# A change to a kernel

A Trainium2 kernel in raw Bass. Each change is traced through the code before it is run; then its result is given, and at the end why.

## The inputs

From the reference program:

~~~python
kernel_name = 'mk_gnn_preln_d4_gnn_r32_9f4384'
~~~

The reference program's inputs, by name, type and shape:

~~~text
x: float32 [3125, 128]
src: int32 [50000]
dst: int32 [50000]
edge_attr_128: float32 [50000, 128]
L0_gnn_W1: float32 [128, 128]
L0_gnn_b1: float32 [128]
L0_gnn_W2: float32 [128, 128]
L0_gnn_b2: float32 [128]
L1_gnn_w_node: float32 [128, 128]
L1_gnn_b_node: float32 [128]
L1_gnn_w_edge: float32 [128, 128]
L1_gnn_b_edge: float32 [128]
L1_gnn_ln_n_scale: float32 [128]
L1_gnn_ln_n_offset: float32 [128]
L1_gnn_ln_e_scale: float32 [128]
L1_gnn_ln_e_offset: float32 [128]
L1_gnn_msg_w1: float32 [3, 384, 256]
L1_gnn_msg_b1: float32 [3, 256]
L1_gnn_msg_w2: float32 [3, 256, 128]
L1_gnn_msg_b2: float32 [3, 128]
L1_gnn_upd_w: float32 [3, 256, 128]
L1_gnn_upd_b: float32 [3, 128]
L1_gnn_ln_scale: float32 [3, 128]
L1_gnn_ln_offset: float32 [3, 128]
L2_gnn_W: float32 [1, 128]
L3_gnn_W1: float32 [128, 128]
L3_gnn_b1: float32 [128]
L3_gnn_W2: float32 [128, 128]
L3_gnn_b2: float32 [128]
~~~

## The kernel

This version passes the check below. Parts that the changes do not touch are left out, as marked.

~~~python
from contextlib import ExitStack
import concourse.bass as bass
from concourse import mybir
F32 = mybir.dt.float32
I32 = mybir.dt.int32
I16 = mybir.dt.int16
F32R = mybir.dt.float32r
BF16 = mybir.dt.bfloat16
ALU = mybir.AluOpType
ACT = mybir.ActivationFunctionType
AX = mybir.AxisListType
N, E, D = 3125, 50000, 128
R = 125
W = N // R
NP = N + 128 - R
T = E // R
G = 256
MAX_GROUPS = E // G + W
# ... lines 19 to 23 left out
CHUNK = 500
U = 5
NC = W // U
class Index:
    def __init__(self, x, scale=1, offset=0):
        self.x, self.scale, self.offset = x, scale, offset
# ... lines 30 to 36 left out
    def value(self):
# ... lines 38 to 42 left out
def at_least(eng, sem, index):
    if index.x is not None or index.offset > 0:
        eng.wait_ge(sem, index.value)
class Chain:
    def __init__(self, eng, sem):
        self.eng, self.sem, self.n, self.i, self.per, self.k = eng, sem, 0, None, 0, 0
    def loop(self, i, per):
        self.i, self.per, self.k = i, per, 0
    def end(self, trips):
        assert self.k == self.per, (self.k, self.per)
        self.n += self.per * trips
        self.i = None
# ... lines 55 to 73 left out
class Part:
# ... lines 75 to 80 left out
    def sb(self, name, shape, dt=F32):
        return self.own.enter_context(self.nc.sbuf_tensor(f"{self.name}_{name}", shape, dt))
    def ps(self, name, shape, dt=F32):
        return self.own.enter_context(self.nc.psum_tensor(f"{self.name}_{name}", shape, dt))
    def sem(self, name):
        return self.ctx.semaphore(f"{self.name}_{name}")
    def block(self):
        return self.own.enter_context(self.nc.Block())
# ... lines 89 to 93 left out
        block = p.block()
# ... lines 95 to 116 left out
        def sb(name, shape, dt=F32, ctx=ctx):
            return ctx.enter_context(nc.sbuf_tensor(name, shape, dt))
        self.ident, self.ident16 = sb("ident", [128, 128]), sb("ident16", [128, 128], BF16)
# ... lines 120 to 126 left out
        self.deg, self.dinv = sb("deg", [128, W, -(-NP // CHUNK)]), sb("dinv", [R, W])
# ... lines 128 to 130 left out
        self.tot, self.before = sb("tot", [R, W], F32, sorting), sb("before", [R, W], F32, sorting)
        self.node0, self.clamped, self.early = (sb(n, [128, 2], F32, sorting) for n in ("node0", "clamped", "early"))
        self.row_idx = sb("row_idx", [128, 2], I32, sorting)
def sort_edges(nc, ctx, K, src, dst):
    A = (128, GROUPS - 128)
    with Part(nc, "sort", ctx) as p:
# ... lines 137 to 140 left out
        cnt, cnt_i, end, groups, begin = (p.sb("cnt", [128, W]), p.sb("cnt_i", [128, W], I32), p.sb("end", [128, W]),
# ... lines 142 to 144 left out
        past, part = p.sb("past", [128, W]), p.sb("part", [128, W])
        g_col, wins, jump, begins = (p.sb(n, [128, 2]) for n in ("g_col", "wins", "jump", "begins"))
        ps_before, ps_cnt, ps_flag, ps_row = (p.ps(n, [128, 512]) for n in ("ps_before", "ps_cnt", "ps_flag", "ps_row"))
        loaded, summed, tots, flagged, placed, rowed, chain = (
            p.sem(n) for n in ("loaded", "summed", "tots", "flagged", "placed", "rowed", "chain"))
        nexts = p.sem("nexts")
        block = p.block()
# ... lines 152 to 170 left out
        def _(dve):
# ... lines 172 to 187 left out
            with dve.Fori(0, W) as v:
                link.loop(v, 1)
                link(nc.vector.tensor_scalar(mask[:, :], K.win[:, :], K.iota_f[0:R, bass.ds(v, 1)], 0.0, ALU.is_equal, ALU.add,
                                             accum_out=K.tot[:, bass.ds(v, 1)]))
# ... lines 192 to 226 left out
def reorder_edges(nc, ctx, K, src, dst, attr, by_window):
    B = 8
    s_src, s_dst, s_attr = by_window
    with Part(nc, "reorder", ctx) as p:
# ... lines 231 to 236 left out
        loaded, chain, begun = p.sem("loaded"), p.sem("chain"), p.sem("begun")
# ... lines 238 to 240 left out
        block = p.block()
# ... lines 242 to 245 left out
        def _(sp):
            with sp.If(unsorted(sp)):
# ... lines 248 to 251 left out
                with sp.Fori(1, T // (2 * B)) as i:
                    for h in range(2):
                        sp.wait_ge(scattered[h], i * (48 * B))
                        sp.dma_start(raws[h][:, :, :], raw[:, bass.ds(i * (2 * B) + h * B, B), :]).then_inc(rows_in[h], 16)
# ... lines 256 to 281 left out
        def _(pool):
            with pool.If(unsorted(pool)):
                with pool.Fori(0, T // (2 * B)) as i:
                    for h in range(2):
                        pool.wait_ge(rows_in[h], i * 16 + 16)
                        pool.sem_inc(begun, 1)
                        pool.wait_ge(staged[h], i * 3 + 3)
                        pool.sem_inc(begun, 1)
# ... lines 290 to 295 left out
def read_slots(nc, ctx, K, given, by_window, rel_rows, x_in):
    A = (128, GROUPS - 128)
    with Part(nc, "slots", ctx) as p:
        both = [p.sb(f"both{a}", [128, 2, G], I32) for a in range(2)]
# ... lines 300 to 302 left out
        ps = p.ps("ps", [128, 4, 512])
        chain = p.sem("chain")
        gathered, ready, turned, stored, xin = (p.sem(n) for n in ("gathered", "ready", "turned", "stored", "xin"))
        block = p.block()
# ... lines 307 to 328 left out
        def _(dve):
# ... lines 330 to 341 left out
            dve.wait_ge(turned, 1)
# ... lines 343 to 349 left out
        def _(pe):
# ... lines 351 to 356 left out
            last.then_inc(turned, 1)
def count_edges(nc, ctx, K, a_dram):
    NB = -(-NP // CHUNK)
    with Part(nc, "count", ctx) as p:
        oh_s, oh_r = p.sb("oh_s", [128, 4, NP], BF16), p.sb("oh_r", [128, 4, 128], BF16)
        a_sb = [p.sb(f"a_sb{u}", [128, NP], BF16) for u in range(2)]
        ps = p.ps("ps", [128, NB, 512])
        ready, used, counted = (p.sem(n) for n in ("ready", "used", "counted"))
        stored = [p.sem(f"stored{u}") for u in range(2)]
        taken = [p.sem(f"taken{c}") for c in range(NB)]
        block = p.block()
# ... lines 368 to 381 left out
        def _(pe):
            def tile(t, first, last, w):
# ... lines 384 to 392 left out
                if last:
                    pe.wait_ge(counted, w * NB + NB)
                    pe.sem_inc(used, 1)
                else:
                    ins.then_inc(used, 1)
            pe.sem_inc(used, 4)
# ... lines 399 to 407 left out
        def _(act):
            def window(w, u, n):
                act.wait_ge(stored[u], n * 16 + 16)
                for c in range(NB):
                    n = min(CHUNK, NP - c * CHUNK)
                    act.wait_ge(counted, w * NB + (c + 1))
                    nc.scalar.activation(a_sb[u][:, c * CHUNK:c * CHUNK + n], ps[:, c, 0:n], ACT.Copy,
                                         accum_out=K.deg[:, bass.ds(w, 1), c]).then_inc(taken[c], 1)
                for c in range(NB):
                    act.wait_ge(taken[c], w + 2)
                act.dma_start(a_dram[bass.ds(w, 1), :, :].rearrange("a p n -> p (a n)"), a_sb[u][:, :]).then_inc(stored[u], 16)
            for u in range(2):
                act.sem_inc(stored[u], 16)
            for c in range(NB):
                act.sem_inc(taken[c], 1)
# ... lines 423 to 428 left out
def pipeline(eng, count, stages):
    leads = [lead for lead, _ in stages]
    begin, end = 4 - min(leads), count - max(leads)
    rounds = (end - begin) // 4
    def peeled(c):
        for lead, f in stages:
            if 0 <= c + lead < count:
                f(Index(None, offset=c + lead), (c + lead) % 4, Index(None, offset=(c + lead) // 4))
    for c in range(-max(leads), begin):
        peeled(c)
    with eng.Fori(0, rounds) as i:
        for j in range(4):
            for lead, f in stages:
                first = begin + j + lead
                f(Index(i, 4, first), first % 4, Index(i, 1, first // 4))
    for c in range(begin + 4 * rounds, count - min(leads)):
        peeled(c)
def encode_edges(nc, ctx, K, attr, attr_by_window, w_edge, b_edge, edges):
    B = 4
    CHUNKS = TILES // B
    with Part(nc, "encode", ctx) as p:
        wt, bias = p.sb("wt", [D, D]), p.sb("bias", [1, B, D])
        bias_h, bias_l, ones = p.sb("bias_h", [1, B * D], F32R), p.sb("bias_l", [1, B * D], F32R), p.sb("ones", [1, 128], F32R)
        two, four = range(2), range(4)
# ... lines 453 to 456 left out
        both = [p.sb(f"both{m}", [128, B, 2, D], F32R) for m in four]
# ... lines 458 to 463 left out
        consts, powered, turned, copied, lin, gelued, moments, rooted, norm_done, back, high_ready, low_ready = (
            p.sem(n) for n in ("consts", "powered", "turned", "copied", "lin", "gelued", "moments",
                               "rooted", "norm_done", "back", "high_ready", "low_ready"))
        begun, chain, bias_split = p.sem("begun"), p.sem("chain"), p.sem("bias_split")
        raw_in = [p.sem(f"raw_in{m}") for m in four]
        stored = [p.sem(f"stored{m}") for m in four]
        block = p.block()
        @block.sync
        def _(sp):
            sp.dma_start(wt[:, :], w_edge).then_inc(consts, 16)
            for b in range(B):
                sp.dma_start(bias[:, b, :], b_edge.rearrange("(a n) -> a n", a=1)).then_inc(consts, 16)
            def loads(table):
                def load(c, m, n):
                    at_least(sp, turned, c - 3)
                    for k in range(B // 2):
                        first = sp.value_load(K.first_of[0:1, bass.ds((c * (B // 2) + k).value, 1)], min_val=0, max_val=E - G)
                        sp.dma_start(raw[m][:, 2 * k:2 * k + 2, :],
                                     table[bass.ds(first, G), :].rearrange("(t l) d -> l t d", l=128)).then_inc(raw_in[m], 16)
# ... lines 483 to 495 left out
        def _(pe):
            def transpose_in(c, m, n):
# ... lines 498 to 502 left out
                ins.then_inc(turned, 1)
            def linear(c, m, n):
# ... lines 505 to 510 left out
                for k in range(B):
                    ins = nc.tensor.matmul(ps_lin[b][:, k, :], raw_t[b][:, k, :], wt[:, :], start=False, stop=k == B - 1,
                                           skip_group_check=True)
# ... lines 514 to 525 left out
        def _(act):
            def copy_in(c, m, n):
# ... lines 528 to 530 left out
                nc.scalar.copy(raw_t[b][:, :, :], ps_in[b][:, :, :]).then_inc(copied, 1)
# ... lines 532 to 536 left out
            def copy_high(c, m, n):
# ... lines 538 to 540 left out
                nc.scalar.copy(both[m][:, :, 0, :], ps_out[b][:, :, :]).then_inc(high_ready, 1)
# ... lines 542 to 552 left out
        def _(dve):
            def take_moments(c, m, n):
# ... lines 555 to 558 left out
                ins.then_inc(chain, 1)
                at_least(dve, chain, c * 2 + 1)
                dve.sem_inc(begun, 1)
                for k in range(B):
                    ins = nc.vector.bn_aggr(mv[b][:, k, :], stats[b][:, k, :])
                ins.then_inc(chain, 1)
# ... lines 565 to 586 left out
def norm_moments(nc, ctx, K, name, x):
    with Part(nc, name, ctx) as p:
        stats, half, var, tmp = p.sb("stats", [R, W, 6]), p.sb("half", [R, W]), p.sb("var", [R, W]), p.sb("tmp", [R, W])
        ready, rooted, chain = p.sem("ready"), p.sem("rooted"), p.sem("chain")
        block = p.block()
# ... lines 592 to 617 left out
def project(nc, ctx, K, name, x, weights, width, finish, norm=False, relu=False, loads=(), extra=None, extra_sb=None):
    def banks(n):
        return [range(a, min(a + n, U)) for a in range(0, U, n)]
    with Part(nc, name, ctx) as p:
        tiles = [p.sb(f"rows{u}", [R, D]) for u in range(U)]
        turned_sb = p.sb("turned", [D, U, 128])
        more = [p.sb(f"more{u}", [D, R]) for u in range(U)] if extra is not None else None
        per_t, per_o = 4, 512 // width
        ps_t = p.ps("ps_t", [128, len(banks(per_t)) * per_t, 128])
        ps_o = p.ps("ps_o", [128, len(banks(per_o)) * per_o, width])
        loaded, staged, turned, copied, product, done = (p.sem(n) for n in ("loaded", "staged", "turned", "copied", "product", "done"))
        link_sem = p.sem("link")
        work = finish(p)
        block = p.block()
# ... lines 632 to 638 left out
        def _(dve):
# ... lines 640 to 642 left out
            dve.sem_inc(done, U)
            with dve.Fori(0, NC) as i:
                link.loop(i, U * work.links)
                for u in range(U):
                    w = i * U + u
                    dve.wait_ge(turned, w + 1)
# ... lines 649 to 657 left out
                for bank in banks(per_o):
                    dve.wait_ge(product, i * U + (bank[-1] + U + 1))
                    for u in bank:
                        work(nc, link, i * U + u, ps_o[0:R, u, :]).then_inc(done, 1)
            link.end(NC)
        @block.tensor
        def _(pe):
            pe.sem_inc(turned, U)
            pe.sem_inc(product, U)
            if loads:
                pe.wait_ge(loaded, 16 * len(loads))
            with pe.Fori(0, NC) as i:
                for bank in banks(per_t):
                    pe.wait_ge(staged, i * U + (bank[-1] + 1))
                    for u in bank:
                        ins = nc.tensor.transpose(ps_t[:, u, 0:R], tiles[u][:, :], K.ident[0:R, 0:R])
                    ins.then_inc(turned, len(bank))
                for bank in banks(per_o):
                    pe.wait_ge(copied, i * U + (bank[-1] + 1))
                    pe.wait_ge(done, i * U + (bank[-1] + 1))
                    for u in bank:
                        ins = nc.tensor.matmul(ps_o[0:R, u, :], turned_sb[:, u, 0:R], weights, start=True, stop=extra is None)
                        if extra is not None:
                            ins = nc.tensor.matmul(ps_o[0:R, u, :], more[u][:, :], extra, start=False, stop=True)
                    ins.then_inc(product, len(bank))
        @block.scalar
        def _(act):
            with act.Fori(0, NC) as i:
                for bank in banks(per_t):
                    act.wait_ge(turned, i * U + (bank[-1] + U + 1))
                    act.wait_ge(product, i * U + (bank[-1] + 1))
                    b = slice(bank[0], bank[-1] + 1)
                    nc.scalar.activation(turned_sb[:, b, 0:R], ps_t[:, b, 0:R], ACT.Relu if relu else ACT.Copy).then_inc(copied, len(bank))
class Finish:
    def __init__(self, links, f):
        self.links, self.f = links, f
    def __call__(self, nc, link, w, product):
        return self.f(nc, link, w, product)
def at(t, w):
    return t[:, bass.ds(w, 1), :].rearrange("p a d -> p (a d)")
# ... lines 698 to 717 stand in the diff
            link(nc.vector.tensor_copy(parts[:, :, 0, :], g[:, :, :]))
            link(nc.vector.tensor_tensor(rest[:, :, :], g[:, :, :], parts[:, :, 0, :], ALU.subtract))
            link(nc.vector.tensor_copy(parts[:, :, 1, :], rest[:, :, :]))
# ... lines 721 to 809 stand in the diff
        ready, rooted, chain = p.sem("ready"), p.sem("rooted"), p.sem("chain")
        block = p.block()
        @block.vector
        def _(dve):
            link = Chain(dve, chain)
            link(nc.vector.tensor_reduce(deg[:, :], K.deg[0:R, :, :], AX.X, ALU.add))
            nc.vector.tensor_scalar(deg[:, :], deg[:, :], 1.0, None, ALU.add).then_inc(ready, 1)
            dve.wait_ge(rooted, 1)
            link(nc.vector.reciprocal(K.dinv[:, :], root[:, :]))
        @block.scalar
        def _(act):
            act.wait_ge(ready, 1)
            nc.scalar.activation(root[:, :], deg[:, :], ACT.Sqrt).then_inc(rooted, 1)
def norm_apply(nc, ctx, K, name, x, out, scale=None, offset=None, relu=False, add_to=None, gelu_first=False):
    with Part(nc, name, ctx) as p:
        if scale is not None:
            scale_sb, offset_sb = p.sb("scale", [128, D]), p.sb("offset", [128, D])
        loaded, chain = p.sem("loaded"), p.sem("chain")
        block = p.block()
        @block.sync
        def _(sp):
            if scale is not None:
                sp.dma_start(scale_sb[:, :], scale.partition_broadcast(128)).then_inc(loaded, 16)
                sp.dma_start(offset_sb[:, :], offset.partition_broadcast(128)).then_inc(loaded, 16)
                sp.wait_ge(loaded, 32)
        @block.vector
        def _(dve):
            link = Chain(dve, chain)
            with dve.Fori(0, NC) as i:
                link.loop(i, 1)
                for u in range(U):
                    w = i * U + u
                    last = nc.vector.tensor_scalar(at(out, w), at(x, w), K.mean[:, bass.ds(w, 1)], K.rstd[:, bass.ds(w, 1)],
                                                   ALU.subtract, ALU.mult)
                link(last)
            link.end(NC)
            if relu:
                link(nc.vector.tensor_scalar(out[:, :, :], out[:, :, :], 0.0, None, ALU.max))
            if scale is not None:
                dve.wait_ge(loaded, 32)
                link(nc.vector.tensor_tensor(out[:, :, :], out[:, :, :], scale_sb[0:R, :].unsqueeze(1).to_broadcast([R, W, D]), ALU.mult))
# ... lines 851 to 853 left out
def gelu_nodes(nc, ctx, K, t):
    with Part(nc, "gelu", ctx) as p:
        done = p.sem("done")
        block = p.block()
        @block.scalar
        def _(act):
            nc.scalar.activation(t[:, :, :], t[:, :, :], ACT.Gelu_apprx_tanh).then_inc(done, 1)
            act.wait_ge(done, 1)
def message_weights(nc, ctx, K, name, M, w1, b1, w2, b2, e_scale, e_offset):
    with Part(nc, name, ctx) as p:
# ... lines 864 to 867 left out
        ps = p.ps("ps", [128, 512])
        loaded, ready, done, chain = (p.sem(n) for n in ("loaded", "ready", "done", "chain"))
        block = p.block()
# ... lines 871 to 880 left out
        def _(dve):
# ... lines 882 to 886 left out
            nc.vector.tensor_scalar(of_b[:, :], K.ones[:, 0:R], of[:, 0:1], None, ALU.mult).then_inc(ready, 1)
            dve.wait_ge(done, 1)
            link(nc.vector.tensor_tensor(M.b_r[:, :], b1_sb[0:R, :], ps[0:R, 0:H], ALU.add))
        @block.tensor
        def _(pe):
            pe.wait_ge(loaded, 16 * len(loads))
            pe.wait_ge(ready, 1)
            nc.tensor.matmul(ps[0:R, 0:H], of_b[:, :], raw[:, :], start=True, stop=True).then_inc(done, 1)
# ... lines 895 to 897 left out
        block = p.block()
# ... lines 899 to 902 left out
def messages(nc, ctx, K, name, M, p_dram, edges, rel_rows):
    with Part(nc, name, ctx) as p:
        four, two = range(4), range(2)
# ... lines 906 to 916 left out
        ps_t = [p.ps(f"ps_t{h}", [128, 4, 128]) for h in two]
        ps2 = p.ps("ps2", [128, 2, 512])
        ps_a = [p.ps(f"ps_a{q}", [128, 512]) for q in two]
        oht_ready, oh_ready, added, biased, rest_ready, cleared = (
            p.sem(n) for n in ("oht_ready", "oh_ready", "added", "biased", "rest_ready", "cleared"))
        first, turned, second, summed, banked = (p.sem(n) for n in ("first", "turned", "second", "summed", "banked"))
        relu1, relu2, idx_ready = (p.sem(n) for n in ("relu1", "relu2", "idx_ready"))
        begun, ended = p.sem("begun"), p.sem("ended")
        rel_in = [p.sem(f"rel_in{m}") for m in four]
        e_in = [p.sem(f"e_in{m}") for m in four]
        gathered = [[p.sem(f"gathered{m}{h}") for h in two] for m in four]
        block = p.block()
        def steps(eng):
            total = eng.value_load(K.bases[0:1, W:W + 1], min_val=1, max_val=MAX_GROUPS)
            return ((total + 3) >> 2) << 2, (total + 3) >> 2
        def groups(eng, step):
            total = eng.value_load(K.bases[0:1, W:W + 1], min_val=1, max_val=MAX_GROUPS)
# ... lines 934 to 939 left out
        def _(sp):
            def load(g, m, waits):
                if waits:
                    at_least(sp, oht_ready, g - 3)
                sp.dma_start(rel_b[m][:, :], rel_rows[bass.ds(g.value, 1), :].to_broadcast([128, 256])).then_inc(rel_in[m], 16)
                if waits:
                    at_least(sp, first, g * 2 - 6)
                sp.dma_start(edge[m][:, :, :, :].rearrange("p t c l -> p (t c l)").bitcast(F32),
                             edges[:, bass.ds((g * 2).value, 2), :, :].rearrange("p t c l -> p (t c l)")).then_inc(e_in[m], 16)
# ... lines 949 to 955 left out
            sp.sem_inc(ended, 1)
        @block.gpsimd
        def _(pool):
            def gather(g, m, waits):
                nc.gpsimd.tensor_copy(idx[m][:, :], K.sender[:, bass.ds((g * 2).value, 2)]).then_inc(idx_ready, 1)
                at_least(pool, idx_ready, g + 1)
                if waits:
                    pool.sem_inc(begun, 1)
# ... lines 964 to 966 left out
            def step(g, k, turn):
                at_least(pool, added, g * 2 + 2)
                pool.sem_inc(begun, 1)
# ... lines 970 to 977 left out
            pool.sem_inc(begun, 1)
        @block.vector
        def _(dve):
# ... lines 981 to 989 left out
            def add(g, m, n, h, waits):
                at_least(dve, gathered[m][h], n * 16 + 16)
                at_least(dve, first, g * 2 + (h + 1))
                if waits:
                    at_least(dve, turned, g * 2 - 1 + h)
                nc.vector.tensor_tensor(hid[h][:, :], ps1[h][:, 0:H], got[m][:, h, :], ALU.add).then_inc(added, 1)
# ... lines 996 to 1000 left out
            def step(g, k, turn):
# ... lines 1002 to 1008 left out
                nc.vector.tensor_tensor(msg_b[:, :, :], ps2[:, :, 0:D], M.b2[:, :].unsqueeze(1).to_broadcast([128, 2, D]),
                                        ALU.add).then_inc(biased, 1)
# ... lines 1011 to 1020 left out
            dve.sem_inc(oh_ready, 2)
            dve.sem_inc(rest_ready, 1)
            dve.sem_inc(banked, 2)
            dve.sem_inc(biased, 1)
# ... lines 1025 to 1030 left out
            total, _ = steps(dve)
            w = dve.value_load(K.win_of[0:1, bass.ds(total, 1)], min_val=0, max_val=W - 1)
            dve.wait_ge(summed, total + 2)
            dve.wait_ge(banked, total + 2)
            nc.vector.tensor_tensor(M.agg[:, bass.ds(w * R, R)], M.agg[:, bass.ds(w * R, R)], ps_a[1][:, 0:R], ALU.add).then_inc(banked, 1)
        @block.tensor
        def _(pe):
            def products(g, q, m, n, h, w, waits):
# ... lines 1039 to 1048 left out
                nc.tensor.matmul(out, oh_t[q][0:R, h * 128:(h + 1) * 128], at(M.recv_h, w), start=False, stop=True).then_inc(first, 1)
            def turn_hidden(g, h, waits):
# ... lines 1051 to 1055 left out
                ins.then_inc(turned, 1)
# ... lines 1057 to 1063 left out
            def sums(q, m):
                for h in two:
                    for part in (msg_l[q], msg_h[q]):
                        ins = nc.tensor.matmul(ps_a[q][:, 0:R + 1], part[:, h, :], oh[m][:, h, :],
                                               start=(h == 0 and part is msg_l[q]), stop=(h == 1 and part is msg_h[q]))
                ins.then_inc(summed, 1)
            def step(g, k, turn):
                q = k % 2
                w = pe.value_load(K.win_of[0:1, bass.ds((g + 2).value, 1)], min_val=0, max_val=W - 1)
                products(g + 1, 1 - q, *nth(turn, k, 1), 0, w, True)
                turn_hidden(g, 1, True)
                message(g, 0)
                products(g + 1, 1 - q, *nth(turn, k, 1), 1, w, True)
                turn_hidden(g + 1, 0, True)
                message(g, 1)
                at_least(pe, banked, g + 1)
                at_least(pe, rest_ready, g + 1)
                at_least(pe, oh_ready, g * 2 + 2)
                sums(1 - q, (k + 3) % 4)
            pe.sem_inc(summed, 1)
            pe.sem_inc(second, 1)
            w = pe.value_load(K.win_of[0:1, 1:2], min_val=0, max_val=W - 1)
            for h in two:
                products(ZERO, 0, 0, ZERO, h, w, False)
            turn_hidden(ZERO, 0, False)
            groups(pe, step)
            total, _ = steps(pe)
            pe.wait_ge(banked, total + 1)
            pe.wait_ge(rest_ready, total + 1)
            pe.wait_ge(oh_ready, total * 2 + 2)
            sums(1, 3)
        @block.scalar
        def _(act):
            def relu_turned(g, h, waits):
                at_least(act, turned, g * 2 + (h + 1))
                if waits:
                    at_least(act, second, g * 2 + h)
                nc.scalar.activation(hid_t[h][:, :, :], ps_t[h][:, 0:2, :], ACT.Relu).then_inc(relu1, 1)
            def step(g, k, turn):
                q = k % 2
                relu_turned(g, 1, True)
                relu_turned(g + 1, 0, True)
                at_least(act, biased, g + 2)
                at_least(act, summed, g + 1)
                nc.scalar.activation(msg_h[q][:, :, :], msg_b[:, :, :], ACT.Relu).then_inc(relu2, 1)
# ... lines 1109 to 1142 stand in the diff
            sp.wait_ge(s_out, 1)
# ... lines 1144 to 1220 stand in the diff
        self.we_h, self.we_l = p.sb("we_h", [D, H], F32R), p.sb("we_l", [D, H], F32R)
        self.b2, self.b_r = p.sb("b2", [128, D]), p.sb("b_r", [R, H])
        self.send, self.recv = p.sb("send", [R, W, H]), [p.sb("recv", [R, H])]
        self.recv_h, self.recv_l = p.sb("recv_h", [R, W, H], F32R), p.sb("recv_l", [R, W, H], F32R)
        self.agg = p.sb("agg", [D, N])
def scaled_by_dinv(K, g):
    return lambda p: Finish(0, lambda nc, link, w, product: nc.vector.tensor_scalar(
        at(g, w), product, K.dinv[:, bass.ds(w, 1)], None, ALU.mult))
def plus_row(out, row):
    return lambda p: Finish(0, lambda nc, link, w, product: nc.vector.tensor_tensor(at(out, w), product, row[0:R, :], ALU.add))
def into_tables(M):
    def f(nc, link, w, product):
        link(nc.vector.tensor_tensor(M.recv[0][:, :], product[:, H:2 * H], M.b_r[:, :], ALU.add))
        link(nc.vector.tensor_copy(at(M.recv_h, w), M.recv[0][:, :]))
        link(nc.vector.tensor_tensor(at(M.recv_l, w), M.recv[0][:, :], at(M.recv_h, w).bitcast(F32), ALU.subtract))
        return nc.vector.tensor_copy(at(M.send, w), product[:, 0:H])
    return lambda p: Finish(3, f)
def turn_weights(nc, ctx, K, name, w, out):
    with Part(nc, name, ctx) as p:
        raw, ps = p.sb("raw", [D, D]), p.ps("ps", [128, 512])
        loaded, turned, copied = p.sem("loaded"), p.sem("turned"), p.sem("copied")
        block = p.block()
        @block.sync
        def _(sp):
            sp.dma_start(raw[:, :], w).then_inc(loaded, 16)
        @block.tensor
        def _(pe):
            pe.wait_ge(loaded, 16)
            nc.tensor.transpose(ps[:, 0:D], raw[:, :], K.ident[:, :]).then_inc(turned, 1)
        @block.vector
        def _(dve):
            dve.wait_ge(turned, 1)
            nc.vector.tensor_copy(out[:, :], ps[:, 0:D]).then_inc(copied, 1)
            dve.wait_ge(copied, 1)
# ... lines 1255 to 1257 left out
        block = p.block()
# ... lines 1259 to 1262 left out
def gcn(nc, ctx, K, name, at_dram, w1, b1, w2, b2, a_dram=None, turn=False):
    with Part(nc, name, ctx) as p:
        w_sb, g, hid = p.sb("w", [D, D]), p.sb("g", [R, W, D]), p.sb("hid", [R, W, D])
        norm_moments(nc, ctx, K, name + "_norm", K.x)
        for n, (w, b) in enumerate(((w1, b1), (w2, b2))):
# ... lines 1268 to 1271 left out
            spread(nc, ctx, K, f"{name}_spread{n}", g, b, K.x if n else hid, at_dram, a_dram=None if n else a_dram,
                   relu=not n, residual=K.x if n else None)
def bass_graph_layers(nc, io, out):
    by_window = (nc.dram_tensor("src_by_window", (E, 1), I32, kind="Internal").ap(),
                 nc.dram_tensor("dst_by_window", (E, 1), I32, kind="Internal").ap(),
                 nc.dram_tensor("attr_by_window", (E, D), F32, kind="Internal").ap())
    rel_rows = nc.dram_tensor("rel_rows", (GROUPS, G), F32, kind="Internal").ap()
    a_dram = nc.dram_tensor("a_rows", (W, 128, NP), BF16, kind="Internal").ap()
    at_dram = nc.dram_tensor("a_cols", (W, 128, W * 128), BF16, kind="Internal").ap()
# ... lines 1281 to 1283 left out
    with ExitStack() as kept:
        sorting = ExitStack()
        K = Kept(nc, kept, sorting)
# ... lines 1287 to 1298 left out
        with Part(nc, "l1", None) as p:
            M = Layer(p)
            n_sb, t_sb = p.sb("n", [R, W, D]), p.sb("t", [R, W, D])
            w_sb, w2_sb, b_sb = p.sb("w", [D, D]), p.sb("w_upd", [D, D]), p.sb("b", [128, D])
# ... lines 1303 to 1333 left out
def add_nodes(nc, ctx, K, n_sb):
    with Part(nc, "l1_out", ctx) as p:
        done = p.sem("done")
        block = p.block()
        @block.vector
        def _(dve):
            nc.vector.tensor_tensor(K.x[:, :, :], K.x[:, :, :], n_sb[:, :, :], ALU.add).then_inc(done, 1)
            dve.wait_ge(done, 1)
# ... lines 1342 to 1360 left out
~~~

## The check

Each version is built for the chip and then run in the instruction-level simulator with its race detector on. The run must end, and the outputs must be finite and agree with the reference within bounds. A version can fail by a data race, a semaphore race, a deadlock, NaN or inf, wrong values, a read of memory that it has not written, or a refusal by the build. The simulator fills memory that was never written with NaN and refuses most reads of bytes that still belong to an earlier tile.

## Change 1, to the kernel above

~~~diff
--- before.py
+++ after.py
@@ -698,20 +698,21 @@
 def spread(nc, ctx, K, name, g, bias, out, at_dram, a_dram=None, relu=False, residual=None):
     make = a_dram is not None
     with Part(nc, name, ctx) as p:
+        two, four = range(2), range(4)
         parts = p.sb("parts", [R, W, 3, D], BF16)
         rest = p.sb("rest", [R, W, D])
-        at_sb = [p.sb(f"at{u}", [128, W, 128], BF16) for u in range(2)]
-        a_sb = [p.sb(f"a{u}", [128, NP], BF16) for u in range(2)] if make else None
-        total = p.sb("total", [R, D])
+        at_sb = [p.sb(f"at{m}", [128, W, 128], BF16) for m in four]
+        a_sb = [p.sb(f"a{m}", [128, NP], BF16) for m in four] if make else None
+        total = [p.sb(f"total{b}", [R, D]) for b in two]
         bias_sb = p.sb("bias", [128, D])
-        ps = [p.ps(f"ps{u}", [128, 512]) for u in range(2)]
-        ps_t = [p.ps(f"ps_t{u}", [128, 8, 128], BF16) for u in range(4)] if make else None
-        biased, split, product, done, chain, turned, copied = (
-            p.sem(n) for n in ("biased", "split", "product", "done", "chain", "turned", "copied"))
-        a_in = [p.sem(f"a_in{u}") for u in range(2)]
-        at_out = [p.sem(f"at_out{u}") for u in range(2)]
-        block = p.block()
-        ROUNDS = [(r, min(8, W - 8 * r)) for r in range(4)]
+        ps = [p.ps(f"ps{b}", [128, 512]) for b in two]
+        ps_t = [p.ps(f"ps_t{r}", [128, 8, 128], BF16) for r in four] if make else None
+        biased, split, product, done, chain, added, turned, copied = (
+            p.sem(n) for n in ("biased", "split", "product", "done", "chain", "added", "turned", "copied"))
+        a_in = [p.sem(f"a_in{m}") for m in four]
+        at_out = [p.sem(f"at_out{m}") for m in four]
+        block = p.block()
+        ROUNDS = [(r, range(8 * r, min(8 * r + 8, W))) for r in four]
         @block.vector
         def _(dve):
             link = Chain(dve, chain)
@@ -721,89 +722,84 @@
             link(nc.vector.tensor_tensor(rest[:, :, :], rest[:, :, :], parts[:, :, 1, :], ALU.subtract))
             nc.vector.tensor_copy(parts[:, :, 2, :], rest[:, :, :]).then_inc(split, 1)
             dve.wait_ge(biased, 16)
-            dve.sem_inc(done, 1)
-            def window(w, u):
-                dve.wait_ge(product, w + 2)
-                link(nc.vector.tensor_reduce(total[:, :], ps[u][0:R, 0:3 * D].rearrange("p (c d) -> p d c", c=3), AX.X, ALU.add))
-                link(nc.vector.tensor_tensor(total[:, :], total[:, :], at(g, w), ALU.add))
-                ins = nc.vector.scalar_tensor_tensor(out=total[:, :] if relu or residual is not None else at(out, w),
-                                                     in0=total[:, :], scalar=K.dinv[:, bass.ds(w, 1)],
-                                                     in1=bias_sb[0:R, :], op0=ALU.mult, op1=ALU.add)
+            links = 2 + (relu or residual is not None)
+            def window(c, m, n):
+                b, w = m % 2, c.value
+                at_least(dve, product, c + 1)
+                at_least(dve, done, c - 1)
+                nc.vector.tensor_reduce(total[b][:, :], ps[b][0:R, 0:3 * D].rearrange("p (c d) -> p d c", c=3), AX.X, ALU.add).then_inc(added, 1)
+                at_least(dve, added, c * links + 1)
+                nc.vector.tensor_tensor(total[b][:, :], total[b][:, :], at(g, w), ALU.add).then_inc(added, 1)
+                at_least(dve, added, c * links + 2)
+                ins = nc.vector.scalar_tensor_tensor(out=at(out, w) if links == 2 else total[b][:, :], in0=total[b][:, :],
+                                                     scalar=K.dinv[:, bass.ds(w, 1)], in1=bias_sb[0:R, :], op0=ALU.mult, op1=ALU.add)
+                if links == 3:
+                    ins.then_inc(added, 1)
+                    at_least(dve, added, c * links + 3)
                 if relu:
-                    link(ins)
-                    ins = nc.vector.tensor_scalar(at(out, w), total[:, :], 0.0, None, ALU.max)
+                    ins = nc.vector.tensor_scalar(at(out, w), total[b][:, :], 0.0, None, ALU.max)
                 if residual is not None:
-                    link(ins)
-                    ins = nc.vector.tensor_tensor(at(out, w), total[:, :], at(residual, w), ALU.add)
+                    ins = nc.vector.tensor_tensor(at(out, w), total[b][:, :], at(residual, w), ALU.add)
                 ins.then_inc(done, 1)
-                dve.wait_ge(done, w + 2)
-            links = 2 + bool(relu) + (residual is not None)
-            with dve.Fori(0, W // 2) as i:
-                link.loop(i, 2 * links)
-                for u in range(2):
-                    window(i * 2 + u, u)
-            link.end(W // 2)
-            window(W - 1, 0)
+            pipeline(dve, W, [(0, window)])
         @block.tensor
         def _(pe):
-            def window(w, u, i):
-                if make:
-                    pe.wait_ge(a_in[u], i * 16 + 16)
-                    for r, n in ROUNDS:
-                        pe.wait_ge(copied, w * 4 + (r + 1))
-                        for k in range(n):
-                            c = 8 * r + k
-                            ins = nc.tensor.transpose(ps_t[r][:, k, :], a_sb[u][:, c * R:c * R + 128], K.ident16[:, :])
-                        ins.then_inc(turned, 1)
-                    pe.wait_ge(copied, w * 4 + 8)
-                else:
-                    pe.wait_ge(a_in[u], i * 16 + 16)
-                pe.wait_ge(done, w)
-                for k in range(W):
-                    ins = nc.tensor.matmul(ps[u][0:R, 0:3 * D], at_sb[u][0:R, k, 0:R], parts[:, k, :, :].rearrange("p c d -> p (c d)"),
-                                           start=(k == 0), stop=(k == W - 1))
-                ins.then_inc(product, 1)
-            pe.sem_inc(product, 1)
-            pe.sem_inc(turned, 4)
+            def turn(r, chunks):
+                def f(c, m, n):
+                    if r == 0:
+                        at_least(pe, a_in[m], n * 16 + 16)
+                    at_least(pe, copied, c * 4 + (r - 3))
+                    for k, s in enumerate(chunks):
+                        ins = nc.tensor.transpose(ps_t[r][:, k, :], a_sb[m][:, s * R:s * R + 128], K.ident16[:, :])
+                    ins.then_inc(turned, 1)
+                return f
+            def multiply(r, chunks):
+                def f(c, m, n):
+                    b = m % 2
+                    if r == 0:
+                        at_least(pe, done, c - 1)
+                    if make:
+                        at_least(pe, copied, c * 4 + (r + 1))
+                    elif r == 0:
+                        at_least(pe, a_in[m], n * 16 + 16)
+                    for s in chunks:
+                        ins = nc.tensor.matmul(ps[b][0:R, 0:3 * D], at_sb[m][0:R, s, 0:R], parts[:, s, :, :].rearrange("p c d -> p (c d)"),
+                                               start=(s == 0), stop=(s == W - 1), skip_group_check=True)
+                    if chunks[-1] == W - 1:
+                        ins.then_inc(product, 1)
+                return f
             pe.wait_ge(split, 1)
-            with pe.Fori(0, W // 2) as i:
-                for u in range(2):
-                    window(i * 2 + u, u, i)
-            window(W - 1, 0, W // 2)
+            stages = []
+            for r, chunks in ROUNDS:
+                stages += [(1, turn(r, chunks)), (0, multiply(r, chunks))] if make else [(0, multiply(r, chunks))]
+            pipeline(pe, W, stages)
         @block.sync
         def _(sp):
             sp.dma_start(bias_sb[:, :], bias.partition_broadcast(128)).then_inc(biased, 16)
-            def load(w, u, i):
+            def load(c, m, n):
                 if make:
-                    sp.wait_ge(turned, w * 4)
-                    sp.dma_start(a_sb[u][:, :], a_dram[bass.ds(w, 1), :, :].rearrange("a p n -> p (a n)")).then_inc(a_in[u], 16)
+                    at_least(sp, turned, c * 4 - 12)
+                    sp.dma_start(a_sb[m][:, :], a_dram[bass.ds(c.value, 1), :, :].rearrange("a p n -> p (a n)")).then_inc(a_in[m], 16)
                 else:
-                    sp.wait_ge(product, w)
-                    sp.dma_start(at_sb[u][:, :, :].rearrange("p k r -> p (k r)"),
-                                 at_dram[bass.ds(w, 1), :, :].rearrange("a p n -> p (a n)")).then_inc(a_in[u], 16)
-            with sp.Fori(0, W // 2) as i:
-                for u in range(2):
-                    load(i * 2 + u, u, i)
-            load(W - 1, 0, W // 2)
+                    at_least(sp, product, c - 3)
+                    sp.dma_start(at_sb[m][:, :, :].rearrange("p k r -> p (k r)"),
+                                 at_dram[bass.ds(c.value, 1), :, :].rearrange("a p n -> p (a n)")).then_inc(a_in[m], 16)
+            pipeline(sp, W, [(0, load)])
         if make:
             @block.scalar
             def _(act):
-                act.sem_inc(copied, 4)
-                def window(w, u, i):
-                    act.wait_ge(product, w)
-                    act.wait_ge(at_out[u], i * 16)
-                    for r, n in ROUNDS:
-                        act.wait_ge(turned, w * 4 + (r + 5))
-                        nc.scalar.copy(at_sb[u][:, 8 * r:8 * r + n, :], ps_t[r][:, 0:n, :]).then_inc(copied, 1)
-                    act.wait_ge(copied, w * 4 + 8)
-                    act.dma_start(at_dram[bass.ds(w, 1), :, :].rearrange("a p n -> p (a n)"),
-                                  at_sb[u][:, :, :].rearrange("p k r -> p (k r)")).then_inc(at_out[u], 16)
-                with act.Fori(0, W // 2) as i:
-                    for u in range(2):
-                        window(i * 2 + u, u, i)
-                window(W - 1, 0, W // 2)
-                act.wait_ge(at_out[0], 16 * (W // 2 + 1))
-                act.wait_ge(at_out[1], 16 * (W // 2))
+                def copy(c, m, n):
+                    at_least(act, product, c - 3)
+                    at_least(act, at_out[m], n * 16)
+                    for r, chunks in ROUNDS:
+                        at_least(act, turned, c * 4 + (r + 1))
+                        nc.scalar.copy(at_sb[m][:, 8 * r:8 * r + len(chunks), :], ps_t[r][:, 0:len(chunks), :]).then_inc(copied, 1)
+                    at_least(act, copied, c * 4 + 4)
+                    act.dma_start(at_dram[bass.ds(c.value, 1), :, :].rearrange("a p n -> p (a n)"),
+                                  at_sb[m][:, :, :].rearrange("p k r -> p (k r)")).then_inc(at_out[m], 16)
+                pipeline(act, W, [(0, copy)])
+                for m in four:
+                    act.wait_ge(at_out[m], 16 * len(range(m, W, 4)))
 def sums_to_degrees(nc, ctx, K):
     with Part(nc, "degree", ctx) as p:
         deg, root = p.sb("deg", [R, W]), p.sb("root", [R, W])
@@ -1109,34 +1105,29 @@
             relu_turned(ZERO, 0, False)
             groups(act, step)
 def attend(nc, ctx, K, h, w_row, a_dram, s_dram):
-    NB = (N + CHUNK - 1) // CHUNK
     with Part(nc, "attend", ctx) as p:
+        two, four = range(2), range(4)
         w_sb = p.sb("w", [128, D])
-        prod = p.sb("prod", [R, W, D])
         s_col, s_turned = p.sb("s_col", [R, W]), p.sb("s_turned", [W, R])
         low = p.sb("low", [R, 1])
         srel = p.sb("srel", [R, N])
-        a_sb = [p.sb(f"a{u}", [128, NP], BF16) for u in range(2)]
+        a_sb = [p.sb(f"a{m}", [128, NP], BF16) for m in four]
         member = p.sb("member", [R, N], BF16)
-        masked = [p.sb(f"masked{u}", [R, N]) for u in range(2)]
-        wt_t = p.sb("wt_t", [R, W, R])
-        top, ntop, den, rden = ([p.sb(f"{n}{u}", [R, 1]) for u in range(2)] for n in ("top", "ntop", "den", "rden"))
-        total = p.sb("total", [R, D])
+        masked = [p.sb(f"masked{b}", [R, N]) for b in two]
+        wt_t = [p.sb(f"wt_t{b}", [R, W, R]) for b in two]
+        prod = wt_t[0][:, :, :].rearrange("p a b -> p (a b)")
+        top, ntop, den, rden = ([p.sb(f"{n}{b}", [R, 1]) for b in two] for n in ("top", "ntop", "den", "rden"))
         ps_s = p.ps("ps_s", [128, 512])
-        ps_t = p.ps("ps_t", [128, 4, 512])
-        ps_o = [p.ps(f"ps_o{u}", [128, 512]) for u in range(2)]
+        ps_t = [p.ps(f"ps_t{j}", [128, 512]) for j in four]
+        ps_o = [p.ps(f"ps_o{b}", [128, 512]) for b in two]
         w_in, scored, s_ready, s_out, s_stored, s_in, chain = (p.sem(n) for n in ("w_in", "scored", "s_ready", "s_out", "s_stored", "s_in", "chain"))
-        topped, exped, weighted, turned, copied, product, done = (
-            p.sem(n) for n in ("topped", "exped", "weighted", "turned", "copied", "product", "done"))
-        a_in = [p.sem(f"a_in{u}") for u in range(2)]
-        begun = p.sem("begun")
-        block = p.block()
-        GROUPS_K = [(g, min(4, W - 4 * g)) for g in range(NB)]
-        def windows(eng, f):
-            with eng.Fori(0, W // 2) as i:
-                for u in range(2):
-                    f(i * 2 + u, u, i)
-            f(W - 1, 0, W // 2)
+        membered, maxed, topped, exped, weighted, bounded, inverted, turned, copied, product, done, begun = (
+            p.sem(n) for n in ("membered", "maxed", "topped", "exped", "weighted", "bounded", "inverted", "turned",
+                               "copied", "product", "done", "begun"))
+        a_in = [p.sem(f"a_in{m}") for m in four]
+        block = p.block()
+        BANKS = [(j, range(4 * j, min(4 * j + 4, W))) for j in range(-(-W // 4))]
+        NB = len(BANKS)
         @block.sync
         def _(sp):
             sp.dma_start(w_sb[:, :], w_row.to_broadcast([128, D])).then_inc(w_in, 16)
@@ -1144,77 +1135,95 @@
             sp.dma_start(s_dram.rearrange("(w p) -> w p", p=R), s_turned[:, :]).then_inc(s_stored, 16)
             sp.wait_ge(s_stored, 16)
             sp.dma_start(srel[:, :], s_dram.partition_broadcast(R)).then_inc(s_in, 16)
-            def load(w, u, i):
-                sp.wait_ge(weighted, w)
-                sp.dma_start(a_sb[u][:, :], a_dram[bass.ds(w, 1), :, :].rearrange("a p n -> p (a n)")).then_inc(a_in[u], 16)
-            windows(sp, load)
+            def load(c, m, n):
+                at_least(sp, weighted, c - 3)
+                sp.dma_start(a_sb[m][:, :], a_dram[bass.ds(c.value, 1), :, :].rearrange("a p n -> p (a n)")).then_inc(a_in[m], 16)
+            pipeline(sp, W, [(0, load)])
         @block.vector
         def _(dve):
             link = Chain(dve, chain)
             dve.wait_ge(w_in, 16)
-            link(nc.vector.tensor_tensor(prod[:, :, :], h[:, :, :], w_sb[0:R, :].unsqueeze(1).to_broadcast([R, W, D]), ALU.mult))
-            nc.vector.tensor_reduce(s_col[:, :], prod[:, :, :], AX.X, ALU.add).then_inc(scored, 1)
+            for a, n in ((0, 12), (12, W - 12)):
+                part = prod[:, 0:n * D].rearrange("p (w d) -> p w d", d=D)
+                link(nc.vector.tensor_tensor(part, h[:, a:a + n, :], w_sb[0:R, :].unsqueeze(1).to_broadcast([R, n, D]), ALU.mult))
+                link(nc.vector.tensor_reduce(s_col[:, a:a + n], part, AX.X, ALU.add))
+            dve.sem_inc(scored, 1)
             dve.wait_ge(s_ready, 1)
             nc.vector.tensor_copy(s_turned[:, :], ps_s[0:W, 0:R]).then_inc(s_out, 1)
             dve.wait_ge(s_in, 16)
             link(nc.vector.tensor_reduce(low[:, :], srel[:, :], AX.X, ALU.min))
             link(nc.vector.tensor_scalar(srel[:, :], srel[:, :], low[:, 0:1], None, ALU.subtract))
-            dve.sem_inc(weighted, 1)
-            dve.sem_inc(done, 1)
-            def window(w, u, i):
-                dve.wait_ge(a_in[u], i * 16 + 16)
-                link(nc.vector.tensor_scalar(member[:, :], a_sb[u][0:R, 0:N], 1.0, None, ALU.min))
-                dve.wait_ge(turned, w * NB)
+            def take_max(c, m, n):
+                b = m % 2
+                at_least(dve, a_in[m], n * 16 + 16)
+                nc.vector.tensor_scalar(member[:, :], a_sb[m][0:R, 0:N], 1.0, None, ALU.min).then_inc(membered, 1)
+                at_least(dve, membered, c + 1)
+                at_least(dve, turned, c * NB - NB)
                 dve.sem_inc(begun, 1)
-                link(nc.vector.tensor_tensor_reduce(out=masked[u][:, :], in0=member[:, :], in1=srel[:, :], scale=1.0, scalar=0.0,
-                                                    op0=ALU.mult, op1=ALU.max, accum_out=top[u][:, 0:1]))
-                nc.vector.tensor_scalar(ntop[u][:, :], top[u][:, :], -1.0, None, ALU.mult).then_inc(topped, 1)
-                dve.wait_ge(exped, w + 1)
-                ins = nc.vector.tensor_tensor_reduce(out=masked[u][:, :], in0=masked[u][:, :], in1=a_sb[u][0:R, 0:N], scale=1.0, scalar=0.0,
-                                                     op0=ALU.mult, op1=ALU.add, accum_out=den[u][:, 0:1])
-                ins.then_inc(weighted, 1)
-                dve.wait_ge(weighted, w + 2)
-                link(nc.vector.tensor_scalar(den[u][:, :], den[u][:, :], 1e-20, None, ALU.max))
-                link(nc.vector.reciprocal(rden[u][:, :], den[u][:, :]))
-                dve.wait_ge(product, w + 1)
-                nc.vector.scalar_tensor_tensor(out=at(K.x, w), in0=ps_o[u][0:R, 0:D], scalar=rden[u][:, 0:1], in1=at(K.x, w),
+                nc.vector.tensor_tensor_reduce(out=masked[b][:, :], in0=member[:, :], in1=srel[:, :], scale=1.0, scalar=0.0,
+                                               op0=ALU.mult, op1=ALU.max, accum_out=top[b][:, 0:1]).then_inc(maxed, 1)
+                at_least(dve, maxed, c + 1)
+                nc.vector.tensor_scalar(ntop[b][:, :], top[b][:, :], -1.0, None, ALU.mult).then_inc(topped, 1)
+            def weigh(c, m, n):
+                b = m % 2
+                at_least(dve, exped, c + 1)
+                nc.vector.tensor_tensor_reduce(out=masked[b][:, :], in0=masked[b][:, :], in1=a_sb[m][0:R, 0:N], scale=1.0, scalar=0.0,
+                                               op0=ALU.mult, op1=ALU.add, accum_out=den[b][:, 0:1]).then_inc(weighted, 1)
+            def add(c, m, n):
+                b, w = m % 2, c.value
+                at_least(dve, weighted, c + 1)
+                nc.vector.tensor_scalar(den[b][:, :], den[b][:, :], 1e-20, None, ALU.max).then_inc(bounded, 1)
+                at_least(dve, bounded, c + 1)
+                at_least(dve, done, c - 1)
+                nc.vector.reciprocal(rden[b][:, :], den[b][:, :]).then_inc(inverted, 1)
+                at_least(dve, inverted, c + 1)
+                at_least(dve, product, c + 1)
+                nc.vector.scalar_tensor_tensor(out=at(K.x, w), in0=ps_o[b][0:R, 0:D], scalar=rden[b][:, 0:1], in1=at(K.x, w),
                                                op0=ALU.mult, op1=ALU.add).then_inc(done, 1)
-            with dve.Fori(0, W // 2) as i:
-                link.loop(i, 2 * 4)
-                for u in range(2):
-                    window(i * 2 + u, u, i)
-            link.end(W // 2)
-            window(W - 1, 0, W // 2)
+            pipeline(dve, W, [(1, take_max), (0, weigh), (-1, add)])
         @block.scalar
         def _(act):
-            act.sem_inc(copied, NB)
-            def window(w, u, i):
-                act.wait_ge(topped, w + 1)
-                nc.scalar.activation(masked[u][:, :], masked[u][:, :], ACT.Exp, bias=ntop[u][:, 0:1]).then_inc(exped, 1)
-                act.wait_ge(product, w)
-                for g, n in GROUPS_K:
-                    act.wait_ge(turned, w * NB + (NB + g + 1))
-                    nc.scalar.copy(wt_t[:, 4 * g:4 * g + n, :], ps_t[0:R, g % 4, 0:n * R].rearrange("p (k r) -> p k r", r=R)).then_inc(copied, 1)
-            windows(act, window)
+            def exponent(c, m, n):
+                b = m % 2
+                at_least(act, topped, c + 1)
+                nc.scalar.activation(masked[b][:, :], masked[b][:, :], ACT.Exp, bias=ntop[b][:, 0:1]).then_inc(exped, 1)
+            def copy(c, m, n):
+                b = m % 2
+                at_least(act, product, c - 1)
+                for j, chunks in BANKS:
+                    at_least(act, turned, c * NB + (j + 1))
+                    k = len(chunks)
+                    nc.scalar.copy(wt_t[b][:, 4 * j:4 * j + k, :], ps_t[j % 4][0:R, 0:k * R].rearrange("p (k r) -> p k r", r=R)).then_inc(copied, 1)
+            pipeline(act, W, [(1, exponent), (0, copy)])
         @block.tensor
         def _(pe):
             pe.wait_ge(scored, 1)
             nc.tensor.transpose(ps_s[0:W, 0:R], s_col[:, :], K.ident[0:R, 0:R]).then_inc(s_ready, 1)
-            pe.sem_inc(turned, NB)
-            def window(w, u, i):
-                pe.wait_ge(weighted, w + 2)
-                for g, n in GROUPS_K:
-                    pe.wait_ge(copied, w * NB + (NB + g - 3))
-                    for k in range(n):
-                        c = 4 * g + k
-                        ins = nc.tensor.transpose(ps_t[0:R, g % 4, k * R:(k + 1) * R], masked[u][:, c * R:(c + 1) * R], K.ident[0:R, 0:R])
+            def turn(j, chunks):
+                def f(c, m, n):
+                    if j == 0:
+                        at_least(pe, weighted, c + 1)
+                    at_least(pe, copied, c * NB + (j - 3))
+                    for k, s in enumerate(chunks):
+                        ins = nc.tensor.transpose(ps_t[j % 4][0:R, k * R:(k + 1) * R], masked[m % 2][:, s * R:(s + 1) * R], K.ident[0:R, 0:R])
                     ins.then_inc(turned, 1)
-                pe.wait_ge(copied, w * NB + 2 * NB)
-                pe.wait_ge(done, w)
-                for k in range(W):
-                    ins = nc.tensor.matmul(ps_o[u][0:R, 0:D], wt_t[:, k, :], h[:, k, :], start=(k == 0), stop=(k == W - 1))
-                ins.then_inc(product, 1)
-            windows(pe, window)
+                return f
+            def multiply(j, chunks):
+                def f(c, m, n):
+                    b = m % 2
+                    if j == 0:
+                        at_least(pe, done, c - 1)
+                    at_least(pe, copied, c * NB + (j + 1))
+                    for s in chunks:
+                        ins = nc.tensor.matmul(ps_o[b][0:R, 0:D], wt_t[b][:, s, :], h[:, s, :], start=(s == 0), stop=(s == W - 1),
+                                               skip_group_check=True)
+                    if chunks[-1] == W - 1:
+                        ins.then_inc(product, 1)
+                return f
+            stages = []
+            for j, chunks in BANKS:
+                stages += [(1, turn(j, chunks)), (0, multiply(j, chunks))]
+            pipeline(pe, W, stages)
 class Layer:
     def __init__(self, p):
         self.w_sr, self.w_e, self.w2 = p.sb("w_sr", [D, 2 * H]), p.sb("w_e", [D, H]), p.sb("w2", [128, 2, D])
~~~

### Trace

1. The diff, in order.
   - `spread` buffers: `at_sb` and `a_sb` go from 2 to 4, `total` from 1 to 2. `ps` stays at two banks and `ps_t` at four. `added` is new, and `a_in` and `at_out` become four each.
   - `spread` DVE: `window` runs through `pipeline` with `product`, `done`, `added`.
   - `spread` PE: `turn` (lead 1) and `multiply` (lead 0) are interleaved per round.
   - `spread` SP and ACT: `load` and `copy` use a ring of four.
   - `attend` buffers: four `a_sb`, two `wt_t`, `prod` as a view of `wt_t[0]`, `ps_t` as four tensors, new semaphores.
   - `attend` SP: `load` waits on `weighted`.
   - `attend` DVE: scores in two halves, then `take_max`, `weigh`, `add` at leads 1, 0, -1.
   - `attend` ACT: `exponent` (lead 1), `copy` (lead 0).
   - `attend` PE: `turn` (lead 1), `multiply` (lead 0) per bank.

2. Space. `spread` grows by 2x6400 + 2x6256 + 512 = 25824 bytes per partition, to 84160, with 26112 from `gcn` beside it. `attend` holds about 95 KB. The printed buffers stay far from the roughly 208 KiB usable. PSUM: `spread` 2+4 banks, `attend` 1+4+2 = 7 of 8. The lifetime of `self.ctx.semaphore` is in left-out lines, so the semaphore total cannot be formed.

3. `pipeline` by hand, count 25. Leads (1, 0): begin 4, end 24, 5 rounds, c = 4..23 in the loop, peeled -1..3 and 24. Leads (1, 0, -1): begin 5, end 24, 4 rounds, c = 5..20, peeled -1..4 and 21..25. Lead 0 alone: loop 4..23, then 24. Each stage meets 0..24 once, and `first % 4` matches the peeled slot.

4. `spread` PSUM ring. Could `turn(c+1, r)` overwrite `ps_t[r]` before ACT reads it? It waits for `copied` at (c+1)*4 + r - 3 = 4c + r + 1, exactly the count of `copy` for (c, r). With c = 0, r = 0 that is 1. Each round owns its bank, so this is closed. `ps[b]` is rewritten for c after `done` reaches c - 1, so window c-2 has finished on DVE.

5. `spread` SBUF rings. SP reloads `a_sb[m]` at `turned` 4c-12, which is the last transpose of c-4. In the other form it reloads `at_sb[m]` at `product` c-3. ACT rewrites `at_sb[m]` after `product` c-3 and `at_out[m]` 16n, so both readers of c-4 have ended. The final waits are 7*16 for m = 0 and 6*16 for the others, matching the stores. `total[b]` waits for `done` c-1, and `added` rises 3 per window with `links` = 3 in both calls (relu, then residual). For c = 24 the waits are 73, 74, 75.

6. `spread` accumulation. The `start` at s = 0 clears bits only in `ps[b]`'s bank. The interleaved transposes write `ps_t` banks, so the partial sum of 25 matmuls survives. The last round is `range(24, 25)`; its slice is 3000:3128, and NP is 3128. Nothing stands open there.

7. `attend` scores. `prod` has 3125 columns and the halves use 1536 and 1664. Both links order reuse, and `sem_inc(scored, 1)` follows the linked reduction. ACT first writes `wt_t[0]` long after, behind `topped` and `turned`.

8. `attend` DVE state. `masked[b]` for c is rewritten after `turned` reaches 7c - 7 + 0 = 7(c-1), all transposes of c-2. `member` is rewritten after `maxed` for c-1 was awaited. `den[b]` is rewritten by `weigh(c)` after `add(c-2)` awaited `inverted`. `rden[b]` waits for `done` c-1. `a_sb[m]` waits for `weighted` c-3, the last reader of c-4. `wt_t[b]` waits for `product` c-1. These all hold.

9. `attend` PSUM ring. NB = 7 and banks are `ps_t[j % 4]`, so a window uses banks 0,1,2,3,0,1,2. The wait is `at_least(pe, copied, c * NB + (j - 3))`. Inside a window, j = 4 waits for 7c + 1, the copy of j = 0: right. Across windows, which copy frees bank 0 for `turn(c+1, 0)`? The last user is j = 4 of window c, whose copy is count 7c + 5. The wait asks for 7(c+1) - 3 = 7c + 4, one short. With c = 0, it passes at 4 while the copy of j = 4 needs 5.

10. Same for the others: j = 1 waits for 7c + 5, and bank 1 is freed at 7c + 6 (copy of j = 5). j = 2 waits for 7c + 6, and bank 2 is freed at 7c + 7. j = 3 waits for 7c + 7, while bank 3 was freed at 7c + 4, so only that one is safe.

11. Does another wait cover it? The old body had `pe.wait_ge(copied, w * NB + 2 * NB)` before its matmuls, so all seven copies of w were finished before window w+1 began transposing. That wait is gone. Now the PE order is `turn(1, 0)`, `multiply(0, 0)` (copied 1), `turn(1, 1)`, `multiply(0, 1)` (copied 2), and so on; `multiply(0, 6)`, which asks for 7, comes after `turn(1, 6)`. So no earlier PE wait exceeds 4 at `turn(1, 0)`.

12. Could `weighted` c+2 imply the copy? `weigh(c+1)` waits for `exped` c+2, and on ACT `exponent(c+1)` stands before `copy(c)`. The preceding `take_max(c+2)` waits for `turned` 7(c+1), transposes and not copies. `add(c-1)`, earlier still, needs only `product` c, whose matmuls cover copies of c-1. No path leads from the copy of (c, 4) to `turn(c+1, 0)`.

13. Concretely, after ACT finishes copy 4 of window 0, PE may transpose `masked[1]` into `ps_t[0]` while ACT's fifth copy reads that tensor. The Trainium skill's PSUM page says TensorE writing against ScalarE reading one bank and quadrant at once is a collision that hardware does not arbitrate. The partitions 0..124 overlap fully.

14. Deadlock check. `turn(c+1, 0)` needs `weigh(c+1)`, which needs turns of c from the previous PE iteration. `add(c)` follows `weigh(c+1)` and needs `multiply(c, 6)`, which can proceed once ACT copies run. No cycle appears.

15. Weighing: `spread` closes on its own counts. In `attend` the seven-over-four ring is one copy short at j = 0, 1, 2 for every window after the first, with no order from elsewhere. Wrong values could follow from an early overwrite, but the unordered pair comes first, so the forecast is a data race on `ps_t`.

Verdict before the run: it fails with a data race (chance of passing: 4 in 100).

### Result

The version failed with a data race.

~~~text
PsumBankConflict: PSUM bank conflict (core 0): PE WRITE(attend_ps_t0) and the earlier Activation READ(attend_ps_t0) both use PSUM bank 1, partitions 0-31, and nothing orders them: the earlier instruction is Activation instruction #2648 and engine PE is only synchronized with Activation instructions through #2647.
Prior Instruction I-12471 : ACT TensorCopy wait:S[attend_turned]>=5 out=[dt.float32@attend_wt_t0_set+2000:[[3125, 125], [1, 500]]] in=[dt.float32@attend_ps_t0_set:[[512, 125], [1, 500]]]  update:S[attend_copied]++1
Current Instruction I-12725 :  PE Matmult wait:S[attend_copied]>=4 out=[dt.float32@attend_ps_t0_set:[[512, 125], [1, 125]]] in=[dt.float32@ident_set:[[128, 125], [1, 125]], dt.float32@attend_masked1_set:[[3125, 125], [1, 125]]] start_tensor_calc=True stop_tensor_calc=True is_transpose=True tile_size=(128, 128) tile_position=(0, 0) 
~~~

## Trying a fix

Step 9 found it: PE's write of attend_ps_t0 waited for attend_copied >= 4, while ACT's prior read, behind attend_turned >= 5, is the fifth copy. Step 10's shortfalls at j = 1 and j = 2 need the same extra count. The spread ring, one bank per round, has no such slip.

~~~diff
--- before.py
+++ after.py
@@ -1204,5 +1204,5 @@
                     if j == 0:
                         at_least(pe, weighted, c + 1)
-                    at_least(pe, copied, c * NB + (j - 3))
+                    at_least(pe, copied, c * NB + (j - 2 if j < 3 else j - 3))
                     for k, s in enumerate(chunks):
                         ins = nc.tensor.transpose(ps_t[j % 4][0:R, k * R:(k + 1) * R], masked[m % 2][:, s * R:(s + 1) * R], K.ident[0:R, 0:R])
~~~

Turns 0, 1 and 2 of window c+1 now wait for 7c + 5, 7c + 6 and 7c + 7, the copies that free their banks. Those copies need only turns of window c and product c - 1, issued earlier on PE, so no cycle forms. Window 0 still skips its first waits. Space is unchanged. A second fault that stopped behind this one, perhaps in a left-out line, is the remaining risk. Chance of passing: 88 in 100.

The patched version passed the check.

The run confirms that the three raised waits order `ps_t` and that no second fault hid behind the race; the patched version was not run on a chip. The patch cures the fault. Each raised wait asks for the last copy out of its own bank and for no later one. Because `multiply(c, 2)` follows `turn(c+1, 2)`, it now starts after all seven copies of c. The forecast's "need only turns of window c and product c - 1" omits `exponent(c+1)`, ahead of them on ACT; it adds no cycle.

## Why change 1 failed

A PSUM bank's next writer must be ordered after the last reader on another engine in the same bank and quadrant, also across the window boundary, by its own wait or by another that implies it. Here the offset counted four copies back in the stream, and no other wait covered the missing copy.

The parent had the same offset. Its protection was `pe.wait_ge(copied, w * NB + 2 * NB)` before the matmuls. The pair could also collide on a chip (not run), and by the Trainium skill's PSUM page colliding reads mostly get wrong data.

The trace in hindsight. The forecast was right. Step 9 decided it, step 11 named the lost wait, and step 12 ruled out cover through `weighted`. The message confirms the pair for j = 0 between windows 0 and 1; it does not name the pairs for j = 1 and 2. The patched version raises all three waits and leaves j = 3 as it was, which step 10 found safe. Step 2's semaphore total rested on left-out lines; the build of both versions settles that doubt. The passing run settles the simulator side of steps 4 to 8, and of step 14 with the raised waits in place.

To carry over. When a change interleaves one window's writes to shared buffers with the previous window's use and drops a whole-window wait, recompute per buffer which reader came last. Where the groups per window (7) are no multiple of the buffers (4), and each window starts again at buffer 0, "four copies back" can name the wrong copy across the window boundary: here too early for j = 0, 1 and 2, and later than needed for j = 3.
